# A change to a kernel

A Trainium2 kernel in raw Bass. Each change is traced through the code before it is run; then its result is given, and at the end why.

## The inputs

From the reference program:

~~~python
kernel_name = 'mk_seq_preln_d2_jaxref_r8_4c7b14'
~~~

The reference program's inputs, by name, type and shape:

~~~text
L0_attn_z: float32 [4, 1024, 128]
L0_attn_W_qkv: float32 [384, 128]
L0_ffn_w_gate: float32 [352, 128]
L0_ffn_w_up: float32 [352, 128]
L0_ffn_w_down: float32 [128, 352]
L1_attn_w_qkv: float32 [384, 128]
L1_attn_w_out: float32 [128, 128]
L1_attn_b_out: float32 [128]
L1_ffn_router_w: float32 [128, 8]
L1_ffn_w1: float32 [8, 128, 512]
L1_ffn_w2: float32 [8, 512, 128]
L1_ffn_bias: float32 [1, 1, 128]
~~~

## The kernel

This version passes the check below. Parts that the changes do not touch are left out, as marked.

~~~python
from contextlib import ExitStack
import numpy as np
import concourse.bass as bass
from concourse import mybir
F32 = mybir.dt.float32
BF16 = mybir.dt.bfloat16
I32 = mybir.dt.int32
U32 = mybir.dt.uint32
ALU = mybir.AluOpType
ACT = mybir.ActivationFunctionType
AX = mybir.AxisListType
B, N, D = 4, 1024, 128
H, DH = 16, 8
P = 128
TOK = B * N
T = TOK // P
TB = N // P
CH = 512
NCH = TOK // CH
TC = CH // P
HG = 4
G = B * H // HG
VH = DH + 1
VW = 32
# ... lines 25 to 31 left out
E = 8
F = 512
FE = F // P
CAP = TOK // E
SLOTS = 2 * E * CAP
ROW = D + 3
WHO = D + 2
EPS = 1e-5
EXP_BITS = 0x7F800000
HALF_MAGIC = 1.5 * 2.0 ** 22
# ... lines 42 to 48 stand in the diff
        self.engine, self.sem, self.n = engine, sem, 0
    def inc(self, instruction):
        self.n += 1
# ... lines 52 to 57 left out
class Program:
    def __init__(self, nc, ctx):
# ... lines 60 to 65 left out
        self.qs = nc.dram_tensor("q_parts", [PARTS, B * D, N], BF16, kind="Internal").ap()
        self.ks = nc.dram_tensor("k_parts", [PARTS, B * D, N], BF16, kind="Internal").ap()
        self.qr = nc.dram_tensor("q_rot_parts", [PARTS, B * D, N], BF16, kind="Internal").ap()
        self.kr = nc.dram_tensor("k_rot_parts", [PARTS, B * D, N], BF16, kind="Internal").ap()
        self.taken = nc.dram_tensor("tokens_taken", [SLOTS, ROW], F32, kind="Internal").ap()
        self.made = [nc.dram_tensor(f"tokens_made{k}", [TOK, D], F32, kind="Internal").ap() for k in range(2)]
class FfnWeights:
    def __init__(self, p, c):
        nc = p.nc
        def sb(name, shape):
            return c.enter_context(nc.sbuf_tensor(name, shape, F32))
# ... lines 77 to 89 left out
    def load(self, sp, w_gate, w_up, w_down):
        sp.dma_start(self.rawd[:, :], w_down).then_inc(self.s_w, 16)
        for k, w in enumerate((w_gate, w_up)):
            sp.dma_start(self.raw[:, 3 * k:3 * k + 2, :], w[0:2 * P, :].rearrange("(t q) d -> q t d", q=P)).then_inc(self.s_w, 16)
        sp.wait_ge(self.s_z, 2)
        for k, w in enumerate((w_gate, w_up)):
            sp.dma_start(self.raw[0:FC[2][1], 3 * k + 2, :], w[2 * P:I, :]).then_inc(self.s_w, 16)
# ... lines 97 to 131 left out
def load_phase(p, x, fw, w_gate, w_up, w_down):
    nc = p.nc
    with ExitStack() as c:
        s_x = [c.enter_context(nc.semaphore(f"batch_loaded{b}")) for b in range(B)]
# ... lines 136 to 138 left out
        def _(sp):
            xv = x.rearrange("b (t p) d -> p (b t) d", p=P)
            for b in range(B):
                sp.dma_start(p.X[:, b * TB:(b + 1) * TB, :], xv[:, b * TB:(b + 1) * TB, :]).then_inc(s_x[b], 16)
            fw.load(sp, w_gate, w_up, w_down)
        @block.vector
        def _(dve):
            for b in range(B):
# ... lines 147 to 149 left out
        def _(pool):
# ... lines 151 to 155 left out
            for m in (p.ident, p.identb):
                ch.inc(pool.affine_select(out=m[:, :], in_=m[:, :], compare_op=ALU.not_equal, fill=1.0,
                                          base=0, pattern=[[-1, P]], channel_multiplier=1))
            ch.inc(pool.affine_select(out=p.maskb[:, :], in_=p.maskb[:, :], compare_op=ALU.is_gt, fill=0.0,
# ... lines 160 to 179 left out
def project_phase(p, w_qkv, stacks, fw):
# ... lines 181 to 185 left out
    with ExitStack() as c:
        def sb(name, shape, dt=F32):
            return c.enter_context(nc.sbuf_tensor(tag + name, shape, dt))
        def sem(name):
            return c.enter_context(nc.semaphore(name))
# ... lines 191 to 207 left out
        U = len(units)
# ... lines 209 to 216 left out
        def _(pe):
# ... lines 218 to 221 left out
            def bank(u):
                if u >= 2:
                    pe.wait_ge(s_tk, u - 1)
                return psT[u % 2]
# ... lines 226 to 302 left out
        def _(pool):
# ... lines 304 to 309 left out
            pool.wait_ge(stacks.s_clear, stacks.CLEARS)
# ... lines 311 to 313 left out
        def _(sp):
# ... lines 315 to 319 left out
            for u, (ci, k) in enumerate(units):
# ... lines 321 to 324 left out
                if u >= AFTER:
                    if u == AFTER:
                        for i in range(STORES):
                            sp.wait_ge(s_st[i], 16 * len(range(i, u + 1, STORES)))
                        sp.wait_ge(stacks.s_clear, stacks.CLEARS)
                    for to, src, s_ld in first_group[:SHARE]:
                        sp.dma_start(to, src).then_inc(s_ld, 16)
                    del first_group[:SHARE]
            for i in range(STORES):
                sp.wait_ge(s_st[i], 16 * len(range(i, U, STORES)))
class Values:
# ... lines 336 to 341 left out
    def fill(self, pool, st, g):
        pool.tensor_copy(self.v[st][:, :, :, 0:DH], self.values[:, bass.ds(g, 1), :, :].rearrange(
            "p o t (h d) -> p (o t) h d", d=DH)).then_inc(self.s_v, 1)
class Plain(Values):
# ... lines 346 to 364 left out
    def top_copies(self, g):
        todo = []
# ... lines 367 to 379 left out
    def rest_copies(self, g):
        todo = []
# ... lines 382 to 392 left out
        for to, src in self.top_copies(g):
            sp.dma_start(to, src).then_inc(self.s_lt[g % self.SETS], 16)
    def load_rests(self, sp, g):
        for to, src in self.rest_copies(g):
            sp.dma_start(to, src).then_inc(self.s_lr[g % 2], 16)
class Rotary(Values):
    def __init__(self, p, c):
# ... lines 400 to 402 left out
        self.stacks = [[c.enter_context(nc.sbuf_tensor(f"rotary_stack{n}_{i}", [P, HG, N], BF16)) for i in range(2)]
                       for n in range(len(self.sources))]
        self.s_ld = [c.enter_context(nc.semaphore(f"stacks_loaded{i}")) for i in range(2)]
        self.CLEARS = 2 * (len(self.sources) + 1)
        self.LOAD = 16 * PARTS * len(self.sources)
# ... lines 408 to 412 left out
    def copies(self, st, g):
        todo = []
# ... lines 415 to 423 left out
    def load(self, sp, st, g):
        for dst, src in self.copies(st, g):
            sp.dma_start(dst, src).then_inc(self.s_ld[st], 16)
def softmax_phase(p, stacks, rotary, fw):
# ... lines 428 to 451 left out
    with ExitStack() as c:
        def sb(name, shape, dt=F32):
            return c.enter_context(nc.sbuf_tensor(name, shape, dt))
        def sem(name):
            return c.enter_context(nc.semaphore(name))
# ... lines 457 to 464 left out
        psM = [c.enter_context(nc.psum_tensor(f"psM{i}", [P, 2, CH], F32)) for i in range(2)]
        psO = c.enter_context(nc.psum_tensor("psO", [P, CH], F32))
        s_sh = sem("shift_loaded")
        s_s, s_e = sem("scores_made"), sem("exps_done")
# ... lines 469 to 478 left out
        def _(pe):
# ... lines 480 to 502 left out
            def two_scores(g, half, i):
                cq, j = half // TB, half % TB
                u0 = (g * HALVES + half) * HG + i
                for part, (q, k) in enumerate(((tq[g % 3], tk[g % 3]), (xq[g % 2], xk[g % 2]))):
                    for n in range(2):
# ... lines 508 to 514 left out
                        if part == 1:
                            ins.then_inc(s_s, 1)
            def av(g, half, part):
                n = g * HALVES + half
                cq, j = half // TB, half % TB
                if part == 0:
                    if half == 0:
                        pe.wait_ge(stacks.s_v, g + 1)
# ... lines 523 to 532 left out
            def tops_of(g):
                pe.wait_ge(stacks.s_lt[g % 3], stacks.TOP_LOAD * (g // 3 + 1))
            def exp_group(g):
                pe.wait_ge(stacks.s_lr[g % 2], stacks.REST_LOAD * (g // 2 + 1))
# ... lines 537 to 576 left out
        def _(act):
            def keep(g, cq):
                act.wait_ge(s_av, g * HALVES + (cq + 1) * TB)
                if cq == 0 and g >= 2:
                    act.wait_ge(s_m, use["merge", g - 2, 0] + 1)
                act.activation(O[g % 2][:, cq * CH:(cq + 1) * CH], psO[:, :], ACT.Copy).then_inc(s_ev, 1)
            for g in range(G):
                for half in range(HALVES):
# ... lines 585 to 587 left out
                    for i, h in enumerate(HEADS):
                        u = n * HG + i
                        act.wait_ge(s_s, u + 1)
# ... lines 591 to 598 left out
        def _(dve):
# ... lines 600 to 627 left out
            def merge(g):
                n = use["merge", g, 0]
                b, hg = g // HG, g % HG
                ps = psM[n % 2][:, :, :].rearrange("p e (x w) -> p (e x) w", w=VW)
# ... lines 632 to 634 left out
                dve.reciprocal(rd[:, :], ps[:, :, DH]).then_inc(s_mg, 1)
                dve.wait_ge(s_mg, 2 * g + 1)
                dve.tensor_tensor(y[:, :, :], ps[:, :, 0:DH], bc(rd[:, :], DH), ALU.mult).then_inc(s_r, 1)
# ... lines 638 to 651 left out
        def _(pool):
            rotary.clear(pool)
            for g in range(2, G):
                pool.wait_ge(s_av, (g - 1) * HALVES)
                stacks.fill(pool, g % 2, g)
        @block.sync
        def _(sp):
            stacks.load_tops(sp, 1)
            stacks.load_rests(sp, 1)
            stacks.load_tops(sp, 2)
            for g in range(G):
# ... lines 663 to 666 left out
                if g:
                    sp.wait_ge(s_s, g * UNITS)
                    if g + 1 < G:
                        stacks.load_rests(sp, g + 1)
                    if g + 2 < G:
                        stacks.load_tops(sp, g + 2)
# ... lines 673 to 694 left out
        kind, n, h = num
# ... lines 696 to 716 left out
def paced(tasks, banks, kept, patient=()):
    left, done, order = list(tasks), {}, []
    names = {t[0] for t in left}
    vector, bank, now = 0.0, [0.0] * banks, 0.0
    while left:
        best = None
        for t in left:
            label, kind, cost, needs, first = t
            if any(x in names and x not in done for x in needs):
                continue
            ready = max([first] + [done[x] for x in needs if x in done])
            if kind == "slot":
                at = max(ready, min(bank))
# ... lines 730 to 734 left out
            key = begin - (URGENT if label[0] == "m" and ready <= vector else 0.0) + (PATIENT if label in patient else 0.0)
            if best is None or key < best[0]:
                best = (key, begin, at, t)
        _, begin, at, t = best
        label, kind, cost, needs, first = t
        while kept and kept[0] <= begin:
            kept.pop(0)
# ... lines 742 to 744 left out
        if kind in ("slot", "vector"):
            vector = end
        if kind == "slot":
            bank[bank.index(min(bank))] = end + 0.5
        done[label] = end
        now = max(now, at)
# ... lines 751 to 758 stand in the diff
        tasks.append((("x", n, c), "slot", 0.7, [("round_x", n, c)], 0.0))
    for t in range(TB):
        tasks.append((("g", n, t), "slot", 0.5, [("x", n, t // TC)], 0.0))
    tasks.append((("silu", n), "other", 6.0, [("g", n, t) for t in range(TB)], 0.0))
    for t in range(TB):
        tasks.append((("u", n, t), "slot", 0.5, [("silu", n)], 0.0))
        if t % 2:
            tasks.append((("round_h", n, t // 2), "vector", 7.0, [("u", n, t), ("u", n, t - 1)], 0.0))
    for c in range(2):
        for t in range(c * TC, (c + 1) * TC):
            tasks.append((("h", n, t), "slot", 0.55, [("round_h", n, t // 2), ("d", n, c - 1)], 0.0))
        tasks.append((("d", n, c), "slot", 0.7, [("h", n, t) for t in range(c * TC, (c + 1) * TC)], 0.0))
        tasks.append((("stats", n, c), "vector", 1.2, [("d", n, c)], 0.0))
    tasks.append((("norm", n, "p"), "vector", 3.8, [("stats", n, 0), ("stats", n, 1)], 0.0))
    for c in range(2):
        tasks.append((("apply", n, "p", c), "vector", 1.4, [("norm", n, "p")], 0.0))
        tasks.append((("px", n, c), "slot", 0.7, [("apply", n, "p", c)], 0.0))
    earlier = []
    for c in range(2):
        for k in range(2):
            tasks.append((("a", n, c, k), "slot", 2.5, [("px", n, c)] + earlier, 0.0))
            tasks.append((("s", n, c, k), "slot", 3.0, [("a", n, c, k)], 0.0))
# ... lines 781 to 787 stand in the diff
    return [(("m", g, half), "slot", 0.9, [("m", g, half - 1), ("fy", g // HG - 1, half)], first) for half in range(2)]
def choice_tasks(b, first):
    tasks = []
    for c in range(2):
# ... lines 792 to 802 stand in the diff
    tasks.append((("choose", b), "vector", 8.0, [("choice_exp", b)], first))
    tasks.append((("ps", b), "slot", 3.0, [("choose", b)], first))
    tasks.append((("send", b), "other", 0.5, [("ps", b)], first))
    return tasks
def late_phase(p, fw, stacks, s_sent, rotary, w_qkv, w_out, b_out, router):
    nc = p.nc
    seq = causal_order()
    sums = causal_sums(seq)
    U = len(seq)
    place = {s: i for i, s in enumerate(seq)}
    done = {x: i + 1 for i, (_, x) in enumerate(sorted(sums.items()))}
    SUMS = len(done)
    made = [place["den", d // TB, d % TB] for d in range(NDEN)]
# ... lines 816 to 834 stand in the diff
    for i, plan in enumerate(plans):
        n0 = len(bank_of)
        for _, label in plan:
# ... lines 838 to 844 stand in the diff
    by_act, kept_at, counts = set(), {}, {"dve": 0, "act": 0}
    for label, k in use.items():
        act_keeps = label[1] == 0 and label[0] in ("x", "g", "h", "px")
# ... lines 848 to 852 left out
    slot_label = list(use)
    lead_kept = {e: max(kept_at[x][1] for x in slot_label[:LEAD_SLOTS] if kept_at[x][0] == e) for e in ("act", "dve")}
    rows_at, units, hq_at = {}, [], {}
    for plan in plans:
        for _, label in plan:
            if label[0] == "round_x":
                rows_at["x", label[1], label[2]] = len(rows_at) + 1
            if label[0] == "apply" and label[2] != "f":
                rows_at["px" if label[2] == "p" else "rt", label[1], label[3]] = len(rows_at) + 1
# ... lines 862 to 866 left out
    with ExitStack() as c:
        def sb(name, shape, dt=F32):
            return c.enter_context(nc.sbuf_tensor(name, shape, dt))
        def sem(name):
            return c.enter_context(nc.semaphore(name))
        values = sb("late_values", [P, 2 * HG, TB, HG * DH])
        pr = [sb(f"cprobs{i}", [P, HG, 2, CH]) for i in range(2)]
        ex = [sb(f"exps{i}", [P, 2, CH], BF16) for i in range(EX)]
        O = [sb(f"rotary_sums{i}", [P, N]) for i in range(2)]
        den = sb("den", [P, G * NDEN])
# ... lines 877 to 886 left out
        rot, rot2 = area[:, 0:CH], area[:, CH:2 * CH]
        rest = area[:, 2 * CH:4 * CH].rearrange("p (b n) -> p b n", b=2)
        PART = PARTS * CH // 2
# ... lines 890 to 896 stand in the diff
        rd = sb("l_rden", [P, NDEN])
        tri, ones = sb("r_tri", [P, P]), sb("r_ones", [P, P])
        ids_i, ids = sb("r_ids_i", [P, E], I32), sb("r_ids", [P, E])
        top, total = sb("r_top", [P, TB]), sb("r_total", [P, TB])
        lg, e = sb("r_logits", [P, TB, E]), sb("r_ex", [P, TB, E])
        best, which = sb("r_best", [P, TB, 8]), sb("r_which", [P, TB, 8], U32)
        whichf = sb("r_whichf", [P, 2, TB])
        hot, before = sb("r_hot", [P, 2, TB, E]), sb("r_before", [P, 2, TB, E])
        taken, pos, full = sb("r_taken", [P, 2, E]), sb("r_pos", [P, 2, TB]), sb("r_full", [P, 2, TB])
# ... lines 906 to 910 left out
        s_f, s_kd, s_ka = sem("banks_filled"), sem("banks_kept_by_dve"), sem("banks_kept_by_act")
# ... lines 912 to 917 left out
        s_s, s_e = sem("cscores_made"), sem("cexps_done")
# ... lines 919 to 922 left out
        def bank(label):
            return banks[bank_of[use[label]]]
        def wait_kept(engine, label):
            by, count = kept_at[label]
            engine.wait_ge(s_ka if by == "act" else s_kd, count)
        def wait_read(engine, label):
            engine.wait_ge(s_f, use[label] + 1)
# ... lines 930 to 932 left out
        def _(pe):
            def part_of(g, cq, j, h, out):
                a = first_column(cq, j)
                kr, qr = stacks.stacks[3][g % 2], stacks.stacks[2][g % 2]
# ... lines 937 to 943 left out
            def scores(g, u):
                n = g * U + u
                kind, x, y_ = seq[u]
                if n >= 3:
                    pe.wait_ge(s_e, n - 2)
                to = psS[n % 3]
                if kind == "den":
                    q, k = stacks.stacks[0][g % 2], stacks.stacks[1][g % 2]
                    for kh in range(2):
                        ins = pe.matmul(to[:, kh, :], q[:, x, y_ * P:(y_ + 1) * P], k[:, x, kh * CH:(kh + 1) * CH],
                                        start=True, stop=True)
                elif kind == "wide":
                    cq, halves = WIDE[x]
                    for half, pieces in enumerate(halves):
                        for j, col in pieces:
                            a = first_column(cq, j)
                            ins = part_of(g, cq, j, y_, to[:, half, col:col + CH - a])
                else:
                    for h in range(HG):
                        col = h % 2 * LONE
                        ins = part_of(g, x, TC * x + 2, h, to[:, h // 2, col:col + LONE])
                ins.then_inc(s_s, 1)
            def chunk_sum(g, kind, x, chunk):
                if kind == "wide":
                    cq, halves = WIDE[x]
                    parts = halves[chunk]
                    last = place[kind, x, HG - 1]
                else:
                    cq, parts, last = x, [(TC * x + 2, 0)], place[kind, x, 0]
                pe.wait_ge(s_e, g * U + last + 1)
                if (kind, x, chunk) == ("wide", 0, 0):
                    pe.wait_ge(stacks.s_v, g + 1)
                if chunk == 0 and kind == "wide" and x < 2 and (g or x):
                    pe.wait_ge(s_ev, g * 2 + x)
                for j, col in parts:
                    a = first_column(cq, j)
                    for h in range(HG):
                        rhs = pr[QUAD_ORDER.index((kind, x)) % 2][:, h, chunk, col:col + CH - a]
                        ins = pe.matmul(psO[VW * h:VW * h + VH, a:CH], v[g % 2][:, j, h, :], rhs,
                                        start=(j == 0), stop=(kind == "lone"), skip_group_check=True)
                ins.then_inc(s_av, 1)
            def fill(label):
# ... lines 986 to 988 left out
                to = bank(label)
                if earlier[use[label]] is not None:
                    wait_kept(pe, slot_label[earlier[use[label]]])
                if kind in ("x", "px", "rt"):
                    pe.wait_ge(s_rows, rows_at[label])
                    for i in range(TC):
                        t = label[2] * TC + i
                        rows = send[:, n % 2, t, 0:D] if kind == "rt" else xn[:, t, :]
# ... lines 997 to 1027 left out
                elif kind == "fy":
# ... lines 1029 to 1031 left out
                elif kind == "fo":
                    wait_kept(pe, ("fy", n, label[2]))
                    for i in range(TC):
                        ins = pe.matmul(to[:, i * P:(i + 1) * P], yt[:, i * P:(i + 1) * P], wo[:, :], start=True, stop=True)
# ... lines 1036 to 1042 stand in the diff
                    flat = 2 * TB * E
                    pe.matmul(to[:, 0:flat], tri[:, :], hot[:, :, :, :].rearrange("p k t e -> p (k t e)"), start=True, stop=False)
                    ins = pe.matmul(to[:, 0:flat], ones[:, :], before[:, :, :, :].rearrange("p k t e -> p (k t e)"),
# ... lines 1046 to 1059 left out
            ins.then_inc(s_wt, 1)
            pe.wait_ge(s_wk, KEPT)
            for _, label in plans[0]:
# ... lines 1063 to 1088 stand in the diff
            def keep_weights():
                act.wait_ge(s_wt, 1)
                act.activation(wd[:, 0:2, :], banks[1][:, 0:2 * P].rearrange("p (c d) -> p c d", c=2), ACT.Copy).then_inc(s_wk, 1)
# ... lines 1092 to 1107 left out
            def work(label):
                kind, n = label[:2]
                if kind == "silu" and n:
                    wait_kept(act, ("g", n, TB - 1))
                    act.activation(gate[:, :, :], gate[:, :, :], ACT.Silu).then_inc(s_si, 1)
                elif kind == "choice_exp":
                    act.wait_ge(s_sub, n + 1)
                    act.activation(e[:, :, :], e[:, :, :], ACT.Exp).then_inc(s_ex, 1)
                elif label in by_act:
                    act.wait_ge(s_f, use[label] + 1)
                    if kind in ("x", "px"):
                        cc = label[2]
                        if kind == "px":
                            wait_read(act, ("u", n, cc * TC + TC - 1))
                        act.activation(xt[:, cc * CH:(cc + 1) * CH], bank(label), ACT.Copy).then_inc(s_ka, 1)
                    elif kind == "g":
                        act.activation(gate[:, label[2], :], bank(label)[:, 0:I], ACT.Silu).then_inc(s_ka, 1)
                    else:
                        t = label[2]
                        if t >= TC:
                            wait_read(act, ("d", n, t // TC - 1))
                        act.activation(ht[:, t % HTS, :, :], bank(label)[:, 0:3 * P].rearrange("p (c d) -> p c d", c=3),
                                       ACT.Copy).then_inc(s_ka, 1)
            def exps(g, u):
                kind, x, y_ = seq[u]
                n = g * U + u
                if kind == "den":
                    d = x * TB + y_
                    if g * NDEN + d >= EX:
                        act.wait_ge(s_e, made[(d - EX) % NDEN] + (g if d >= EX else g - 1) * U + 1)
                    act.wait_ge(s_s, n + 1)
                    at = g * NDEN + y_ * HG + x
                    act.activation(ex[y_ % EX][:, :, :], psS[n % 3][:, :, :], ACT.Exp, scale=SCALE,
                                   accum_out=den[:, at:at + 1]).then_inc(s_e, 1)
                    return
                quad = QUAD_ORDER.index((kind, x))
                older, other = QUAD_ORDER[quad - 2], g if quad >= 2 else g - 1
                if y_ == 0 and other >= 0:
                    act.wait_ge(s_av, other * SUMS + done[older[0], older[1], 1 if older[0] == "wide" else 0])
                act.wait_ge(s_s, n + 1)
                if kind == "wide":
                    act.activation(pr[quad % 2][:, y_, :, :], psS[n % 3][:, :, :], ACT.Exp, scale=SCALE).then_inc(s_e, 1)
                else:
                    act.activation(pr[quad % 2][:, :, 0, 0:LONE],
                                   psS[n % 3][:, :, :].rearrange("p b (h n) -> p (b h) n", n=LONE), ACT.Exp,
                                   scale=SCALE).then_inc(s_e, 1)
# ... lines 1154 to 1169 stand in the diff
            ch = Chain(dve, s_d)
            applied, rounded = [], []
            def norm(n, kind):
# ... lines 1173 to 1187 left out
            def apply(n, kind, cc):
# ... lines 1189 to 1220 left out
            def round_hidden(n, i):
                after_last_round()
                dve.wait_ge(s_kd, max(kept_at["u", n, 2 * i][1], kept_at["u", n, 2 * i + 1][1]))
# ... lines 1224 to 1227 left out
            def add_rows(n, cc, label):
                xs = p.X[:, n * TB + cc * TC:n * TB + (cc + 1) * TC, :].rearrange("p t d -> p (t d)")
                dve.tensor_tensor(xs, xs, bank(label), ALU.add).then_inc(s_kd, 1)
# ... lines 1231 to 1233 left out
            def two_parts(u, src, release):
# ... lines 1235 to 1243 left out
                else:
                    ins.then_inc(s_kd, 1)
                    dve.wait_ge(s_kd, release)
                dve.tensor_copy(at[:, 1, :], rest[:, u % 2, :]).then_inc(s_p1, 1)
            def plain_unit(label):
# ... lines 1249 to 1251 left out
                ch.link(dve.tensor_tensor(rot[:, :], bank(label), tab[:, 0, at:at + CH], ALU.mult))
                two_parts(unit_at[label], bank(label), kept_at[label][1])
            def turned_unit(label):
                n, cc, k = label[1:]
                at = cc * CH
                dve.tensor_tensor(rot2[:, :], bank(label), tab[:, 1, at:at + CH], ALU.mult).then_inc(s_kd, 1)
                dve.wait_ge(s_kd, kept_at[label][1])
                ch.link(dve.tensor_tensor(rot[:, :], rot[:, :], rot2[:, :], ALU.add))
                two_parts(unit_at[label], rot[:, :], None)
            def merge(label):
                g, half = label[1:]
                b, hg = g // HG, g % HG
                if half == 0:
                    dve.wait_ge(s_e, (g + 1) * U)
                    if g:
                        dve.wait_ge(s_kd, kept_at["m", g - 1, 1][1])
# ... lines 1268 to 1270 left out
                if b and hg == 0:
                    wait_read(dve, ("fy", b - 1, half))
# ... lines 1273 to 1275 left out
                src = bank(label).rearrange("p (t h w) -> p t h w", t=TC, w=VW)[:, :, :, 0:DH]
                to = y[:, half * TC:(half + 1) * TC, hg * HG * DH:(hg + 1) * HG * DH].rearrange("p t (h d) -> p t h d", d=DH)
                dve.tensor_tensor(to, src, r, ALU.mult).then_inc(s_kd, 1)
                if hg == HG - 1:
                    dve.wait_ge(s_kd, kept_at[label][1])
                    dve.engine_nop().then_inc(s_y, 1)
            def stats_out(b, cc):
                dve.wait_ge(s_kd, kept_at["fo", b, cc][1])
# ... lines 1284 to 1287 left out
            def shift_logits(b):
                dve.wait_ge(s_kd, kept_at["l", b, 1][1])
                ch.link(dve.tensor_reduce(top[:, :], lg[:, :, :], AX.X, ALU.max))
                dve.tensor_tensor(e[:, :, :], lg[:, :, :], bc(top[:, :], E), ALU.subtract).then_inc(s_sub, 1)
            def choose(b):
# ... lines 1293 to 1295 left out
                ch.link(dve.tensor_tensor(e[:, :, :], e[:, :, :], bc(total[:, :], E), ALU.mult))
# ... lines 1297 to 1305 left out
                for k in range(2):
                    ch.inc(dve.tensor_tensor(hot[:, k, :, :], ids[:, :].unsqueeze(1).broadcast_to([P, TB, E]),
                                             bc(whichf[:, k, :], E), ALU.is_equal))
# ... lines 1309 to 1316 left out
            def make_slots(label):
# ... lines 1318 to 1320 left out
                dve.tensor_tensor(flat, bank(label)[:, 0:2 * TB * E], flat, ALU.mult).then_inc(s_kd, 1)
                dve.wait_ge(s_kd, kept_at[label][1])
# ... lines 1323 to 1325 left out
                ch.link(dve.tensor_scalar(whichf[:, 1, :], whichf[:, 1, :], float(CAP), float(E * CAP), ALU.mult, ALU.add))
# ... lines 1327 to 1329 left out
            def work(label):
                kind, n = label[:2]
                if kind == "norm":
                    norm(n, label[2])
                elif kind == "apply":
                    apply(n, label[2], label[3])
# ... lines 1336 to 1339 left out
                elif kind == "stats":
                    dve.wait_ge(s_kd, kept_at["d", n, label[2]][1])
                    stats_of(n, label[2])
                elif kind == "stats_out":
                    stats_out(n, label[2])
# ... lines 1345 to 1350 left out
                elif kind == "ps":
                    make_slots(label)
                elif kind in SLOT_KINDS and label not in by_act:
                    dve.wait_ge(s_f, use[label] + 1)
                    cc = label[2]
                    if kind in ("x", "px"):
# ... lines 1357 to 1361 left out
                        dve.tensor_copy(xt[:, cc * CH:(cc + 1) * CH], bank(label)).then_inc(s_kd, 1)
                    elif kind == "g":
# ... lines 1364 to 1366 left out
                        dve.tensor_copy(gate[:, cc, :], bank(label)[:, 0:I]).then_inc(s_kd, 1)
                    elif kind == "u":
# ... lines 1369 to 1372 left out
                        dve.tensor_tensor(gate[:, cc, :], gate[:, cc, :], bank(label)[:, 0:I], ALU.mult).then_inc(s_kd, 1)
                    elif kind == "h":
                        if cc >= TC:
                            wait_read(dve, ("d", n, 0))
                        dve.tensor_copy(ht[:, cc % HTS, :, :], bank(label)[:, 0:3 * P].rearrange("p (c d) -> p c d", c=3)
                                        ).then_inc(s_kd, 1)
                    elif kind in ("d", "fo"):
# ... lines 1380 to 1384 left out
                    elif kind == "v":
                        if n >= 2:
                            dve.wait_ge(stacks.s_v, HG * (n - 1))
                        at = (n % 2) * HG
                        dve.tensor_copy(values[:, at:at + HG, cc * TC:(cc + 1) * TC, :].rearrange("p g t w -> p t g w"),
                                        bank(label).rearrange("p (t g w) -> p t g w", t=TC, g=HG)).then_inc(s_kd, 1)
                        if cc == 1:
# ... lines 1392 to 1402 stand in the diff
            def keep(g, cq):
                dve.wait_ge(s_av, g * SUMS + done["lone", cq, 0])
                if cq == 0 and g >= 2:
                    wait_read(dve, ("m", g - 2, 1))
                dve.tensor_copy(O[g % 2][:, cq * CH:(cq + 1) * CH], psO[:, :]).then_inc(s_ev, 1)
            dve.memset(psO[:, :], 0.0).then_inc(s_oz, 1)
            for to in banks:
# ... lines 1410 to 1430 stand in the diff
            zeros = send[:, :, :, :].rearrange("p b t d -> p (b t d)")
            pool.memset(zeros, 0.0).then_inc(s_zm, 1)
# ... lines 1433 to 1435 left out
            cc.link(pool.iota(ids_i[:, :], pattern=[[1, E]], base=0, channel_multiplier=0))
            cc.inc(pool.tensor_copy(ids[:, :], ids_i[:, :]))
            cc.inc(pool.affine_select(out=tri[:, :], in_=tri[:, :], compare_op=ALU.is_gt, fill=0.0,
# ... lines 1439 to 1450 left out
            def fill_values(g):
                n = g // HG
                pool.wait_ge(s_vk, n + 1)
                if g >= 2:
                    pool.wait_ge(s_av, (g - 1) * SUMS)
                pool.tensor_copy(v[g % 2][:, :, :, 0:DH], values[:, g % (2 * HG), :, :].rearrange(
                    "p t (h d) -> p t h d", d=DH)).then_inc(stacks.s_v, 1)
            def work(label):
                kind, n = label[:2]
                if kind in ("a", "s"):
                    u = unit_at[label]
                    pool.wait_ge(s_p1, u + 1)
                    pool.tensor_tensor(part[u % STORES][:, 2, :], rest[:, u % 2, :], part[u % STORES][:, 1, :],
                                       ALU.subtract).then_inc(s_p2, 1)
                elif kind == "load":
                    fill_values(n * HG)
                    if n == 0:
                        fill_values(1)
                elif kind == "send":
                    if n >= 2:
                        for k in range(2):
                            pool.wait_ge(s_sent[k][n % 2], 16 * TB * (n // 2))
                    pool.iota(send[:, n % 2, :, WHO].bitcast(I32), pattern=[[P, TB]], base=n * N,
                              channel_multiplier=1).then_inc(s_who, 1)
                    pool.wait_ge(s_who, n + 1)
                    pool.wait_ge(s_slot, n + 1)
                    for k in range(2):
                        for i in range(TB):
                            pool.indirect_dma_start(
                                p.taken[:, :], bass.IndirectOffsetOnAxis(ap=slots[:, k, n * TB + i:n * TB + i + 1], axis=0),
                                send[:, n % 2, i, :], None, bounds_check=SLOTS - 1, oob_is_err=False).then_inc(s_sent[k][n % 2], 16)
# ... lines 1482 to 1499 stand in the diff
            sp.dma_start(raw[:, 0:3, :], w_qkv.rearrange("(t p) d -> p t d", p=P)).then_inc(s_w, 16)
            sp.dma_start(raw[:, 3, :], w_out).then_inc(s_w, 16)
            sp.dma_start(bias[:, :], b_out.unsqueeze(0).broadcast_to([P, D])).then_inc(s_w, 16)
            sp.dma_start(rw[:, :], router).then_inc(s_w, 16)
# ... lines 1504 to 1506 left out
            def work(label):
                kind, n = label[:2]
                if kind in ("a", "s"):
                    cc, k = label[2:]
                    u = unit_at[label]
                    to = dst[k if kind == "a" else 2 + k]
                    sp.wait_ge(s_p2, u + 1)
                    sp.dma_start(to[:, n * D:(n + 1) * D, cc * CH:(cc + 1) * CH].rearrange("j p n -> p j n"),
                                 part[u % STORES]).then_inc(s_st[u % STORES], 16)
                elif kind == "load":
                    U1 = 8 * (n + 1)
                    for i in range(STORES):
                        sp.wait_ge(s_st[i], 16 * len(range(i, U1, STORES)))
                    if n == 0:
                        sp.wait_ge(stacks.s_clear, stacks.CLEARS)
                    else:
                        sp.wait_ge(s_s, (n * HG - 1) * U)
                    stacks.load(sp, n * HG % 2, n * HG)
                    if n == 0:
# ... lines 1526 to 1543 stand in the diff
    LOADS = E
    KEPT = 4
    SHARES = (1, 1, 2, 4)
    share = [i for i, n in enumerate(SHARES) for _ in range(n)]
    with ExitStack() as c:
        def sb(name, shape, dt=F32):
            return c.enter_context(nc.sbuf_tensor(name, shape, dt))
        def sem(name):
            return c.enter_context(nc.semaphore(name))
        a, w = sb("e_w1", [P, E, F]), sb("e_w2", [P, E, FE, D])
# ... lines 1554 to 1568 left out
        s_bk = [sem(f"back_loaded{b}") for b in range(B)]
# ... lines 1570 to 1573 left out
        def _(pool):
            for s in range(NS):
                pool.wait_ge(s_yk, s + 1)
                who = xe[s % LOADS][:, :, WHO:ROW].bitcast(U32)
                for t in range(TC):
                    pool.indirect_dma_start(p.made[s // E][:, :], bass.IndirectOffsetOnAxis(ap=who[:, t, :], axis=0),
# ... lines 1580 to 1582 left out
        def _(sp):
            sp.dma_start(bt[:, :], bias.rearrange("a b d -> (a b) d").broadcast_to([P, D])).then_inc(s_b, 16)
            for e in range(E):
# ... lines 1586 to 1590 left out
            def all_scattered(k):
                for i in range(KEPT):
                    sp.wait_ge(s_sc[i], ROWS * (E // KEPT) * (k + 1))
# ... lines 1594 to 1604 left out
            for k in range(2):
                all_scattered(k)
                mv = p.made[k].rearrange("(t p) d -> p t d", p=P)
                for b in range(B):
# ... lines 1609 to 1611 left out
            for b in range(B):
                sp.wait_ge(s_x, 1 + B + b + 1)
                sp.dma_start(ov[:, b * TB:(b + 1) * TB, :], p.X[:, b * TB:(b + 1) * TB, :]).then_inc(s_o, 16)
            sp.wait_ge(s_o, 16 * B)
        @block.tensor
        def _(pe):
# ... lines 1618 to 1624 left out
            def hidden(s):
                if s < E:
                    pe.wait_ge(s_we[share[s]], 32 * SHARES[share[s]])
                pe.wait_ge(s_xk, s + 1)
                for f2 in range(2):
                    if s:
                        pe.wait_ge(s_g, s * 2 + f2 - 1)
                    for f in range(2):
                        at = (2 * f2 + f) * P
                        ins = pe.matmul(psH[f2][:, f, :], a[:, s % E, at:at + P], xet[s % 2][:, :], start=True, stop=True)
                    ins.then_inc(s_h, 1)
            def down(s):
# ... lines 1637 to 1639 left out
                for t in range(TC):
                    for f in range(FE):
                        ins = pe.matmul(psY[s % 2][:, t * P:(t + 1) * P], ht[s % 2][:, f, t * P:(t + 1) * P],
                                        w[:, s % E, f, :], start=(f == 0), stop=(f == FE - 1))
# ... lines 1644 to 1663 left out
        def _(dve):
# ... lines 1665 to 1676 left out
            def add(k, b):
                dve.wait_ge(s_bk[b], 16 * (k + 1))
                dve.wait_ge(s_x, 1 + k * B)
# ... lines 1680 to 1694 left out
def build(nc, ins, outs):
    (z, w_qkv0, w_gate, w_up, w_down, w_qkv1, w_out, b_out, router, w1, w2, bias, cos, sin) = ins
    with ExitStack() as ctx:
        p = Program(nc, ctx)
        s_sent = [[ctx.enter_context(nc.semaphore(f"choice{k}_sent{i}")) for i in range(2)] for k in range(2)]
        with ExitStack() as c0:
            stacks = Rotary(p, c0)
# ... lines 1702 to 1727 left out
    ins = [nc.dram_tensor(n, a.shape, mybir.dt.from_np(a.dtype), kind="ExternalInput").ap() for n, a in arrays.items()]
# ... lines 1729 to 1732 left out
~~~

## The check

Each version is built for the chip and then run in the instruction-level simulator with its race detector on. The run must end, and the outputs must be finite and agree with the reference within bounds. A version can fail by a data race, a semaphore race, a deadlock, NaN or inf, wrong values, a read of memory that it has not written, or a refusal by the build. The simulator fills memory that was never written with NaN and refuses most reads of bytes that still belong to an earlier tile.

## Change 1, to the kernel above

~~~diff
--- before.py
+++ after.py
@@ -42,7 +42,6 @@
 NUDGE = 1.0 - 2.0 ** -24
 MASKED = -1.0e30
 RSQRT_BITS = 1597463007.0
-LOAD_AT = 151.0
 FILL_AT = 12
 class Chain:
     def __init__(self, engine, sem):
@@ -751,8 +750,8 @@
         order.append((now, label))
         left.remove(t)
     return order
-def middle_tasks(n):
-    tasks = [(("norm", n, "f"), "vector", 3.8, [], 0.0)]
+def middle_tasks(n, U):
+    tasks = [(("norm", n, "f"), "vector", 3.8, [("s", n - 1, 1, 1), ("v", n - 1, 1)], 0.0)]
     for c in range(2):
         tasks.append((("apply", n, "f", c), "vector", 1.4, [("norm", n, "f")], 0.0))
         tasks.append((("round_x", n, c), "vector", 5.0, [("apply", n, "f", c)], 0.0))
@@ -781,7 +780,7 @@
             earlier = [("s", n, c, k)]
         tasks.append((("v", n, c), "slot", 0.7, [("px", n, c)], 0.0))
     last = [("s", n, c, k) for c in range(2) for k in range(2)] + [("v", n, c) for c in range(2)]
-    first = LOAD_AT if n else 0.0
+    first = (n * HG - 1) * U + 1.0 if n else 0.0
     tasks.append((("load", n), "other", 0.5, last, first))
     return tasks
 def merge_tasks(g, first):
@@ -792,11 +791,11 @@
         tasks.append((("fy", b, c), "slot", 0.7, [("m", b * HG + HG - 1, c), ("fo", b, c - 1)], first))
         tasks.append((("fo", b, c), "slot", 0.7, [("fy", b, c)], first))
         tasks.append((("stats_out", b, c), "vector", 1.8, [("fo", b, c)], first))
-    tasks.append((("norm", b, "r"), "vector", 3.8, [("stats_out", b, 0), ("stats_out", b, 1)], first))
+    tasks.append((("norm", b, "r"), "vector", 3.8, [("stats_out", b, 0), ("stats_out", b, 1), ("ps", b - 1)], first))
     for c in range(2):
         tasks.append((("apply", b, "r", c), "vector", 1.4, [("norm", b, "r")], first))
     for c in range(2):
-        tasks.append((("rt", b, c), "slot", 0.7, [("apply", b, "r", c), ("l", b, c - 1), ("fo", b, 1)], first))
+        tasks.append((("rt", b, c), "slot", 0.7, [("apply", b, "r", c), ("l", b, c - 1)], first))
         tasks.append((("l", b, c), "slot", 0.2, [("rt", b, c)], first))
     tasks.append((("top", b), "vector", 0.5, [("l", b, 0), ("l", b, 1)], first))
     tasks.append((("choice_exp", b), "other", 2.5, [("top", b)], first))
@@ -816,19 +815,19 @@
     EX, STORES, HTS = 2, 3, TC
     LOAD, v, s_ld = stacks.LOAD, stacks.v, stacks.s_ld
     after = {max(u for u, x in sums.items() if x == ("lone", cq, 0)) + 1: cq for cq in range(2)}
-    kept = sorted(i * U + u for i in range(-1, HG) for u in after if i * U + u >= 0)
+    kept = sorted(g * U + u for g in range(G) for u in after)
     merge_at = max(after) - U + 2.0
-    plans = [paced(middle_tasks(0), 7, [])]
+    tasks, patient = [], set()
     for b in range(B):
-        tasks, patient = [], set()
         if b:
-            tasks += merge_tasks(b * HG - 1, merge_at) + choice_tasks(b - 1, merge_at)
-            patient = {t[0] for t in tasks if t[0][0] not in ("m", "fy", "fo")}
-        if b + 1 < B:
-            tasks += middle_tasks(b + 1)
-        for i in range(HG - 1):
-            tasks += merge_tasks(b * HG + i, (i + 1) * U + merge_at)
-        plans.append(paced(tasks, 1, list(kept), patient))
+            tasks += middle_tasks(b, U)
+        for g in range(b * HG, min((b + 1) * HG, G - 1)):
+            tasks += merge_tasks(g, (g + 1) * U + merge_at)
+        if b < B - 1:
+            choice = choice_tasks(b, (b + 1) * HG * U + merge_at)
+            tasks += choice
+            patient |= {t[0] for t in choice if t[0][0] not in ("fy", "fo")}
+    plans = [paced(middle_tasks(0, U), 7, []), paced(tasks, 1, kept, patient)]
     plans.append(paced(merge_tasks(G - 1, 0.0) + choice_tasks(B - 1, 0.0), 7, []))
     SLOT_KINDS = ("x", "g", "u", "h", "d", "px", "a", "s", "v", "m", "fy", "fo", "rt", "l", "ps")
     use, bank_of, earlier = {}, [], []
@@ -838,7 +837,7 @@
             if label[0] in SLOT_KINDS:
                 k = len(bank_of)
                 use[label] = k
-                ring = 7 if i in (0, B + 1) else 1
+                ring = 1 if i == 1 else 7
                 bank_of.append((k - n0) % ring)
                 earlier.append(max((x for x in range(k) if bank_of[x] == bank_of[k]), default=None))
     LEAD_SLOTS = sum(1 for _, x in plans[0] if x[0] in SLOT_KINDS)
@@ -890,7 +889,7 @@
         part = [x.bitcast(BF16).rearrange("p (j n) -> p j n", j=PARTS) for x in (
             area[:, 4 * CH:4 * CH + PART], ht_area[:, 0:PART], ht_area[:, PART:2 * PART])]
         w = sb("l_w", [P, 5, D])
-        y, yt = sb("l_y", [P, TB, D]), sb("l_yt", [P, CH])
+        y, yt, rt = sb("l_y", [P, TB, D]), sb("l_yt", [P, CH]), sb("l_rt", [P, CH])
         wo, bias, rw = sb("l_wo", [P, D]), sb("l_bias", [P, D]), sb("l_router", [P, E])
         means, stds = [sb(f"l_mv{i}", [P, TB, 2]) for i in range(2)], [sb(f"l_rstd{i}", [P, TB]) for i in range(2)]
         ve, tmp = sb("l_ve", [P, TB]), sb("l_tmp", [P, TB])
@@ -1036,7 +1035,7 @@
                 elif kind == "l":
                     wait_kept(pe, ("rt", n, label[2]))
                     for i in range(TC):
-                        ins = pe.matmul(to[:, i * E:(i + 1) * E], yt[:, i * P:(i + 1) * P], rw[:, :], start=True, stop=True)
+                        ins = pe.matmul(to[:, i * E:(i + 1) * E], rt[:, i * P:(i + 1) * P], rw[:, :], start=True, stop=True)
                 else:
                     pe.wait_ge(s_hot, n + 1)
                     pe.wait_ge(s_c, 5)
@@ -1063,26 +1062,24 @@
                 fill(label)
             pe.wait_ge(s_ka, lead_kept["act"])
             pe.wait_ge(s_kd, lead_kept["dve"])
-            for b in range(B):
-                todo = list(plans[b + 1])
-                for i in range(HG):
-                    g = b * HG + i
-                    pe.wait_ge(s_ld[g % 2], LOAD * (g // 2 + 1))
-                    for u in range(U):
-                        scores(g, u)
-                        if g and u + U in sums:
-                            chunk_sum(g - 1, *sums[u + U])
-                        if u in sums:
-                            chunk_sum(g, *sums[u])
-                        while todo and todo[0][0] <= i * U + u:
-                            fill(todo.pop(0)[1])
-                for _, label in todo:
-                    fill(label)
+            todo = list(plans[1])
+            for g in range(G):
+                pe.wait_ge(s_ld[g % 2], LOAD * (g // 2 + 1))
+                for u in range(U):
+                    scores(g, u)
+                    if g and u + U in sums:
+                        chunk_sum(g - 1, *sums[u + U])
+                    if u in sums:
+                        chunk_sum(g, *sums[u])
+                    while todo and todo[0][0] <= g * U + u:
+                        fill(todo.pop(0)[1])
+            for _, label in todo:
+                fill(label)
             for u in sorted(sums):
                 if u >= U:
                     chunk_sum(G - 1, *sums[u])
             pe.wait_ge(s_e, G * U)
-            for _, label in plans[B + 1]:
+            for _, label in plans[2]:
                 fill(label)
         @block.scalar
         def _(act):
@@ -1154,16 +1151,15 @@
             keep_weights()
             for _, label in plans[0]:
                 work(label)
-            for b in range(B):
-                todo = list(plans[b + 1])
-                for i in range(HG):
-                    for u in range(U):
-                        exps(b * HG + i, u)
-                        while todo and todo[0][0] <= i * U + u:
-                            work(todo.pop(0)[1])
-                for _, label in todo:
-                    work(label)
-            for _, label in plans[B + 1]:
+            todo = list(plans[1])
+            for g in range(G):
+                for u in range(U):
+                    exps(g, u)
+                    while todo and todo[0][0] <= g * U + u:
+                        work(todo.pop(0)[1])
+            for _, label in todo:
+                work(label)
+            for _, label in plans[2]:
                 work(label)
         @block.vector
         def _(dve):
@@ -1392,11 +1388,10 @@
                             dve.wait_ge(s_kd, kept_at[label][1])
                             dve.engine_nop().then_inc(s_vk, 1)
                     elif kind in ("fy", "rt"):
-                        if kind == "fy" and (n or cc):
-                            wait_read(dve, ("fo", n, 0) if cc else ("l", n - 1, 1))
-                        if kind == "rt":
-                            wait_read(dve, ("l", n, 0) if cc else ("fo", n, 1))
-                        dve.tensor_copy(yt[:, :], bank(label)).then_inc(s_kd, 1)
+                        reader, to = ("fo", yt) if kind == "fy" else ("l", rt)
+                        if n or cc:
+                            wait_read(dve, (reader, n, 0) if cc else (reader, n - 1, 1))
+                        dve.tensor_copy(to[:, :], bank(label)).then_inc(s_kd, 1)
                     else:
                         dve.tensor_copy(lg[:, cc * TC:(cc + 1) * TC, :].rearrange("p t e -> p (t e)"),
                                         bank(label)[:, 0:TC * E]).then_inc(s_kd, 1)
@@ -1410,21 +1405,19 @@
                 dve.memset(to[FC[2][1]:P, 2 * P:3 * P], 0.0).then_inc(s_oz, 1)
             for _, label in plans[0]:
                 work(label)
-            for b in range(B):
-                todo = list(plans[b + 1])
-                for i in range(HG):
-                    g = b * HG + i
-                    for u in range(U):
-                        if g and u + U in after:
-                            keep(g - 1, after[u + U])
-                        if u in after:
-                            keep(g, after[u])
-                        while todo and todo[0][0] <= i * U + u:
-                            work(todo.pop(0)[1])
-                for _, label in todo:
-                    work(label)
+            todo = list(plans[1])
+            for g in range(G):
+                for u in range(U):
+                    if g and u + U in after:
+                        keep(g - 1, after[u + U])
+                    if u in after:
+                        keep(g, after[u])
+                    while todo and todo[0][0] <= g * U + u:
+                        work(todo.pop(0)[1])
+            for _, label in todo:
+                work(label)
             keep(G - 1, 1)
-            for _, label in plans[B + 1]:
+            for _, label in plans[2]:
                 work(label)
         @block.gpsimd
         def _(pool):
@@ -1482,18 +1475,16 @@
             for _, label in plans[0]:
                 work(label)
             pool.wait_ge(s_zs, 128)
-            for b in range(B):
-                todo = list(plans[b + 1])
-                for i in range(HG):
-                    g = b * HG + i
-                    for u in range(U):
-                        if u == FILL_AT and (g + 1) % HG and g:
-                            fill_values(g + 1)
-                        while todo and todo[0][0] <= i * U + u:
-                            work(todo.pop(0)[1])
-                for _, label in todo:
-                    work(label)
-            for _, label in plans[B + 1]:
+            todo = list(plans[1])
+            for g in range(G):
+                for u in range(U):
+                    if u == FILL_AT and (g + 1) % HG and g:
+                        fill_values(g + 1)
+                    while todo and todo[0][0] <= g * U + u:
+                        work(todo.pop(0)[1])
+            for _, label in todo:
+                work(label)
+            for _, label in plans[2]:
                 work(label)
         @block.sync
         def _(sp):
@@ -1526,18 +1517,16 @@
                         stacks.load(sp, 1, 1)
             for _, label in plans[0]:
                 work(label)
-            for b in range(B):
-                todo = list(plans[b + 1])
-                for i in range(HG):
-                    g = b * HG + i
-                    for u in range(U):
-                        if u == 1 and (g + 1) % HG and g:
-                            sp.wait_ge(s_s, g * U)
-                            stacks.load(sp, (g + 1) % 2, g + 1)
-                        while todo and todo[0][0] <= i * U + u:
-                            work(todo.pop(0)[1])
-                for _, label in todo:
-                    work(label)
+            todo = list(plans[1])
+            for g in range(G):
+                for u in range(U):
+                    if u == 1 and (g + 1) % HG and g:
+                        sp.wait_ge(s_s, g * U)
+                        stacks.load(sp, (g + 1) % 2, g + 1)
+                    while todo and todo[0][0] <= g * U + u:
+                        work(todo.pop(0)[1])
+            for _, label in todo:
+                work(label)
 def expert_phase(p, s_sent, w1, w2, bias, out):
     nc = p.nc
     NS = 2 * E
~~~

### Trace

1. The diff in order.
- `LOAD_AT` goes.
- `middle_tasks(n, U)`: `norm f` gains the needs `s(n-1,1,1)` and `v(n-1,1)`. `load` gets `first = (n*HG-1)*U + 1`.
- `choice_tasks`: `norm r` gains `ps(b-1)`, and `rt` loses `fo(b,1)`.
- The plans become three: lead (7 banks), one plan for all groups (1 bank), tail (7 banks). `kept` and `first` become global.
- `ring` is 1 for plan 1 only.
- A new SBUF tensor `rt`, `l_rt`, is `[P, CH]` F32. The `l` matmul reads it, and the `fy`/`rt` copies get new waits.
- The loops of all five engines become one walk over `G` groups, with one flush at the end instead of one per batch.

2. Units. `G = 4*16/4 = 16`. The old `LOAD_AT` of 151 matches `3*U + 1` with `U = 50`, so load(1), load(2) and load(3) have `first` 151, 351 and 551. Walk positions run from 0 to 799.

3. `paced` and its needs. `any(x in names and x not in done ...)` ignores labels outside the plan. `s(0,1,1)` from the lead plan and `ps(2)` in the tail are therefore ignored and already earlier in every queue. Inside plan 1 the new needs run middles 1, 2, 3 in turn and choices 0, 1, 2 in turn. No cycle forms: middle(n) needs nothing from a choice, and `m(4,half)` needs `fy(0,half)`, which needs `m(3,half)`.

4. Coverage of merges. `range(b*HG, min((b+1)*HG, G-1))` gives 0..3, 4..7, 8..11 and 12..14, while 15 stays in the tail. Choices 0..2 are in plan 1 and choice 3 is in the tail. `kept` covers all groups and is consumed by only one `paced` call, so its `pop(0)` harms no later plan.

5. Banks. Plan 1 has `ring = 1`, so every slot uses bank 0, and `earlier` is the previous user of bank 0. The fill waits with `wait_kept(pe, slot_label[earlier[use[label]]])`. The tail uses 7 banks only after `pe.wait_ge(s_e, G * U)`. A bank is not refilled before it has been drained, and counts follow `use` order, which DVE walks too.

6. `yt` and `rt`. Does any copy overwrite rows still being read? `fy(n,1)` waits for `("fo", n, 0)`, and `fy(n,0)` for `n > 0` waits for `("fo", n-1, 1)`. `rt(n,1)` waits for `("l", n, 0)`, and `rt(n,0)` for `("l", n-1, 1)`. `fo` alone reads `yt` and `l` alone reads `rt`. `l` first does `wait_kept(pe, ("rt", n, label[2]))`, so the full `rt[:, :]` has been written by `dve.tensor_copy(to[:, :], bank(label))`. The name `rt` clashes with no printed local. Dropping `fo(b,1)` costs no order, because `rt` needs `apply r`, which needs both `stats_out`, each after its `fo`.

7. Lost flush: can PE reach `pe.wait_ge(s_ld[g % 2], ...)` at g = 4 before its fills for batch 1 have been issued? The vector and slot costs of a middle add up to about 94. With 6 for silu, half-unit slot gaps, and merges, a middle takes roughly 110 to 125 positions. Middle(1) ends near 120, before 151 and well before 200. Middle(2) ends near 245 against 400, and middle(3) near 370 against 600. The flush is not needed for loads.

8. Running ahead: `v` overwrites `values` half `n % 2`, with `stacks.s_v >= HG*(n-1)`. For `v(2,0)` near 240 it needs 4; `fill_values(3)` sits at position 112. For `v(3,0)` it needs 8; `fill_values(7)` sits at position 312 and waits for `s_av >= 6*SUMS`, whose last sums come early in group 6. Ties in `paced` go by list position, so `v(3,0)` follows the four `a`/`s` of its own chunk, near 360 to 370. Three middles cost at least 280 in vector work before merges, keeps, silu and slot gaps, so a position before 300 is unlikely. The wait is met without needing later PE work.

9. SP counting. Load(2) waits `s_st[i] >= 16*len(range(i,24,3)) = 128`, and now units 24 and up of middle(3) may have been stored before it. Could a later store fill the count? Units sharing `u % STORES` also share a `part` buffer, but the DVE's reuse wait is in left-out lines of `two_parts`. If reuse is protected there, unit 24 follows completion of unit 21 and the eighth increment is already in. The printed lines show no mixing.

10. Pool at load(2). Load(2), at position 351 or later, calls `fill_values(8)`, waiting `s_av >= 7*SUMS`, while `a`/`s` of middle(3) may straddle that position. Can Pool's block stop PE before group 6's sums finish? PE must get only as far as the last carried sum, `max(after) - 1 - U` positions into group 7. DVE fills two `rest` halves before needing Pool, and PE can fill one more slot after that, roughly ten positions at 3 to 3.5 per unit. `FILL_AT = 12` hints that the carried sums end early, but the exact length of `causal_sums` is left out. This stays a possible deadlock, not a shown one.

11. Loads at each batch edge. `sp.wait_ge(s_s, (n*HG-1)*U)` is 150 for n = 1, meaning groups 0..2 are scored; group 4 replaces group 2 in set 0. The ordinary load skips `(g+1) % HG == 0`, so nothing is loaded twice. `fill_values` runs 3 at 112, 4 in load(1), later than 151 but ahead of 212, and 5 at 212: `s_v` still rises in group order.

12. Merge buffers. `m(4,half)` waits `wait_read(dve, ("fy", 0, half))` before rewriting `y`. `keep(g,0)` waits for `("m", g-2, 1)`, which has an earlier position. Choices share `hot`, `lg` and `e`; the added `ps(b-1)` puts the next `norm r` after their last use in slot making. `send` alternates by `n % 2`, with the Pool wait on `s_sent` kept.

13. Final walk. Group 15's second keep stays outside the loop (`keep(G-1, 1)`), and PE issues the remaining sums after the flush. Leftover tasks concern groups up to 14, so neither waits on the other.

14. Space. `l_rt` adds 2048 bytes per partition. The Trainium skill's SBUF page gives about 208 KiB usable; the printed tensors are large (stacks 64 KiB, probabilities 32 KiB, `X` 16 KiB), and several sizes are left out, so no total can be formed. A refusal stays possible.

15. Weighing. No certain fault appears. The largest doubts are space, then a hang at load(2) where Pool waits inside middle(3)'s units. The riskiest new access is the `rt` copy, closed by `wait_read(dve, (reader, n, 0) if cc else (reader, n - 1, 1))`. The forecast is a pass.

Verdict before the run: it passes the check (chance of passing: 64 in 100).

### Result

The version passed the check. It also gave the right result on a Trainium2 chip.

## Why change 1 passed

A near version deadlocked:

~~~text
DeadlockException: Deadlock detected!
simulate(): machine quiescent with 10 timeline(s) still parked — deadlock:
  Core 0: DVE waits for PE, PE waits for DVE.
  Core 0: DVE is stuck at I-20942 (TensorCopy, kernel.py:1395): banks_filled (Sem153) is 146 and must be >= 200. PE I-14866 (Matmult, kernel.py:1034) would add 1, but comes 4 instructions after I-14862, where PE is stuck; 81 more instructions would add to it.
  Core 0: PE is stuck at I-14862 (EventSemaphore, just before kernel.py:1034): banks_kept_by_dve (Sem154) is 125 and must be >= 126. DVE I-20942 (TensorCopy, kernel.py:1395) would add 1, but DVE is stuck at it; 82 more instructions would add to it.
[cut]
~~~

From that version to this one:

~~~diff
--- before.py
+++ after.py
@@ -792,9 +792,9 @@
         tasks.append((("fo", b, c), "slot", 0.7, [("fy", b, c)], first))
         tasks.append((("stats_out", b, c), "vector", 1.8, [("fo", b, c)], first))
-    tasks.append((("norm", b, "r"), "vector", 3.8, [("stats_out", b, 0), ("stats_out", b, 1)], first))
+    tasks.append((("norm", b, "r"), "vector", 3.8, [("stats_out", b, 0), ("stats_out", b, 1), ("ps", b - 1)], first))
     for c in range(2):
         tasks.append((("apply", b, "r", c), "vector", 1.4, [("norm", b, "r")], first))
     for c in range(2):
-        tasks.append((("rt", b, c), "slot", 0.7, [("apply", b, "r", c), ("l", b, c - 1), ("fo", b, 1)], first))
+        tasks.append((("rt", b, c), "slot", 0.7, [("apply", b, "r", c), ("l", b, c - 1)], first))
         tasks.append((("l", b, c), "slot", 0.2, [("rt", b, c)], first))
     tasks.append((("top", b), "vector", 0.5, [("l", b, 0), ("l", b, 1)], first))
@@ -890,5 +890,5 @@
             area[:, 4 * CH:4 * CH + PART], ht_area[:, 0:PART], ht_area[:, PART:2 * PART])]
         w = sb("l_w", [P, 5, D])
-        y, yt = sb("l_y", [P, TB, D]), sb("l_yt", [P, CH])
+        y, yt, rt = sb("l_y", [P, TB, D]), sb("l_yt", [P, CH]), sb("l_rt", [P, CH])
         wo, bias, rw = sb("l_wo", [P, D]), sb("l_bias", [P, D]), sb("l_router", [P, E])
         means, stds = [sb(f"l_mv{i}", [P, TB, 2]) for i in range(2)], [sb(f"l_rstd{i}", [P, TB]) for i in range(2)]
@@ -1036,5 +1036,5 @@
                     wait_kept(pe, ("rt", n, label[2]))
                     for i in range(TC):
-                        ins = pe.matmul(to[:, i * E:(i + 1) * E], yt[:, i * P:(i + 1) * P], rw[:, :], start=True, stop=True)
+                        ins = pe.matmul(to[:, i * E:(i + 1) * E], rt[:, i * P:(i + 1) * P], rw[:, :], start=True, stop=True)
                 else:
                     pe.wait_ge(s_hot, n + 1)
@@ -1389,9 +1389,8 @@
                             dve.engine_nop().then_inc(s_vk, 1)
                     elif kind in ("fy", "rt"):
-                        if kind == "fy" and (n or cc):
-                            wait_read(dve, ("fo", n, 0) if cc else ("l", n - 1, 1))
-                        if kind == "rt":
-                            wait_read(dve, ("l", n, 0) if cc else ("fo", n, 1))
-                        dve.tensor_copy(yt[:, :], bank(label)).then_inc(s_kd, 1)
+                        reader, to = ("fo", yt) if kind == "fy" else ("l", rt)
+                        if n or cc:
+                            wait_read(dve, (reader, n, 0) if cc else (reader, n - 1, 1))
+                        dve.tensor_copy(to[:, :], bank(label)).then_inc(s_kd, 1)
                     else:
                         dve.tensor_copy(lg[:, cc * TC:(cc + 1) * TC, :].rearrange("p t e -> p (t e)"),
~~~

The easiest place to break was one staging buffer, `yt`, shared by attention output and router. In the near version `fy(n,0)` for `n > 0` did `wait_read` on `("l", n - 1, 1)`, so the order of the plan had to put that `l` first. Once one plan spans all batches, the router tasks of a choice are in `patient` while `fy` and `fo` are not, so `fy` of the next batch can overtake them.

The message fits. DVE at the `TensorCopy` needs `banks_filled` 200 and has 146. PE, before the `fo` matmul, waits for `banks_kept_by_dve` 126, which that copy would supply. PE issues its fills in order, so it cannot reach the `l` fill. By slot counts the pair is likely `fy(1,0)` and `l(0,1)`.

Here `reader, to = ("fo", yt) if kind == "fy" else ("l", rt)` makes `fy` wait only for the previous `fo`. `rt` waits for the previous `l`; within a choice its own need puts that `l` earlier, and between the choices of plan 1 the need `("ps", b - 1)` on `norm r` does: `ps` needs `choose`, `choice_exp`, `top`, `l`. The rule, from code and message: on in-order queues the event waited for must not stand behind the waiter. The kernel before the change flushed each batch's plan, which kept `l` ahead.

The trace in hindsight. The forecast was right, but the decisive hazard was not tested. Step 6 lists the `yt` and `rt` waits and proves no overwrite; it does not ask whether each awaited reader is planned earlier, which is what deadlocked the near version.

Step 3, "choices 0, 1, 2 in turn", is false: the new need holds only from `norm r` on. `fy`, `fo` and `stats_out` of choice `b` need nothing of choice `b-1`'s router part.

The cost sums recheck: a middle costs 93.6, three cost 280.8, and load(2) waits for 128. The positions do not: step 7's 110 to 125 per middle and "middle(3) near 370", and step 8's 360 to 370 for `v(3,0)`, are too low. A middle has 40 slots, so the lead plan and three middles have 160. In the near version, whose plan differs only in needs of router tasks, the stuck `fy` copy is slot 146 by count, and a `fy` of batch 1 or later has a `first` above 400 (with `U = 50`), so middle(3) was still unfinished there. What steps 7 and 8 conclude still held, as the pass shows. `U = 50` is inferred from `LOAD_AT`. Steps 9, 10 and 14 rested on left-out lines. The pass settles the space doubt and, for this plan, the hang at load(2).

To carry over. When per-batch plans are merged into one and a flush disappears, check for every buffer-reuse wait that the awaited reader precedes the waiter in the plan. Split a buffer shared by tasks of different priority, or add a planning need that fixes the order.
